# A change to a kernel

A Trainium2 kernel in raw Bass. Each change is traced through the code before it is run; then its result is given, and at the end why.

## The inputs

From the reference program:

~~~python
kernel_name = 'mk_adaln_ffn_d2_seqx_r8_0a114b'
~~~

The reference program's inputs, by name, type and shape:

~~~text
x: float32 [32, 32, 256]
cond_2048: float32 [32, 256]
L0_cond_b: float32 [256]
L0_ffn_attn_norm_w: float32 [256]
L0_ffn_q_w: float32 [2048, 256]
L0_ffn_k_w: float32 [512, 256]
L0_ffn_v_w: float32 [512, 256]
L0_ffn_o_w: float32 [256, 2048]
L0_ffn_q_norm_w: float32 [128]
L0_ffn_k_norm_w: float32 [128]
L0_ffn_ffn_norm_w: float32 [256]
L0_ffn_gate_w: float32 [8, 256]
L0_ffn_wg: float32 [8, 176, 256]
L0_ffn_wu: float32 [8, 176, 256]
L0_ffn_wd: float32 [8, 256, 176]
L1_cond_ada_w: float32 [256, 1536]
L1_cond_ada_b: float32 [1536]
L1_cond_qkv_w: float32 [256, 6144]
L1_cond_qkv_b: float32 [6144]
L1_cond_out_w: float32 [2048, 256]
L1_cond_out_b: float32 [256]
L1_cond_ffn_w1: float32 [256, 1024]
L1_cond_ffn_b1: float32 [1024]
L1_cond_ffn_w2: float32 [1024, 256]
L1_cond_ffn_b2: float32 [256]
L1_ffn_A: float32 [8, 64, 256]
L1_ffn_B: float32 [8, 256, 64]
L1_ffn_Wr: float32 [8, 256]
L1_ffn_br: float32 [8]
~~~

## The kernel

This version passes the check below. Parts that the changes do not touch are left out, as marked.

~~~python
from contextlib import ExitStack
import numpy as np
import concourse.bass as bass
from concourse import mybir
ALU = mybir.AluOpType
ACT = mybir.ActivationFunctionType
F32 = mybir.dt.float32
U32 = mybir.dt.uint32
F32R = mybir.dt.float32r
AX_X = mybir.AxisListType.X
P = 128
D = 256
DH = 128
DK = D // P
BATCH, SEQ = 32, 32
TOK = BATCH * SEQ
TILES = TOK // P
BT = P // SEQ
HQ, HKV = 16, 4
REP = HQ // HKV
BANK = 512
CHUNKS = TOK // BANK
CB = BANK // SEQ
CT = BANK // P
QKV0 = 2 * HKV * DH + HQ * DH
NPROJ = QKV0 // BANK
NE, INTER = 8, 176
EI = NE * INTER
MI = EI // P
GROUPS = HQ // 4
MLP = 4 * D
MM = MLP // P
RANK = 64
ER = NE * RANK
MR = ER // P
# ... lines 36 to 38 left out
WSLOTS = 6
RAWS = 4
STREAM = 3 * D
SS = 3
# ... lines 43 to 55 left out
def build_program(nc, x_tok, x_T, cond_T, cols, consts, rope_w, w_qkv0, w_o0, w_gate0, w_moe, w_ada,
                  w_attn1, w_ffn1, w_lora, w_r, out):
    with ExitStack() as ctx:
# ... lines 59 to 71 left out
        act_hi = sb("act_hi", [P, DK, TOK], F32R)
        act_lo = sb("act_lo", [P, DK, TOK], F32R)
# ... lines 74 to 82 left out
        bd = sb("bd", [P, 2, 16, BT, SEQ])
# ... lines 84 to 97 left out
        rt = sb("rt", [P, 10, TILES, NE])
        ridx = sb("ridx", [P, TILES, 8], U32)
        bst = sb("bst", [P, TILES, 8])
        ps = ctx.enter_context(nc.psum_tensor("ps", [P, 8, BANK], F32))
        comb_dram = nc.dram_tensor("comb_dram", [2, NE, TOK], F32, kind="Internal").ap()
        def c_(name, k=0, n=1):
            return col[:, COLS[name][0] + k:COLS[name][0] + k + n]
        def k_(name):
            return cst[:, CONSTS[name][0]:CONSTS[name][1]]
        ident = k_("ident")
# ... lines 108 to 112 left out
        hn = yT[:].rearrange("p m n -> p (m n)").rearrange("p (t n) -> p t n", t=TILES)
        attnT4 = attnT.rearrange("p (h b q) -> p h b q", h=HQ, b=BT)
        ropew = sm_e[:].rearrange("p h k -> p (h k)").rearrange("p (i d) -> p i d", i=4)
        wada = bd[:].rearrange("p r a b c -> p (r a b c)")[:, 0:DK * 6 * D].rearrange("p (m n) -> p m n", m=DK)
# ... lines 117 to 123 left out
        NQK = QKV0 - BANK
        NR = 5
        PAIR = 2
# ... lines 127 to 132 left out
        odd = scratch[:, 2 * SEQ + 4:2 * SEQ + 6]
        block_mask = scratch[:, 3 * SEQ:5 * SEQ].rearrange("p (s l) -> p s l", s=PAIR)
        raw_, qr, kn, r2, qkT, v0_ = carve([NR * BANK, NQK, BANK, BANK, NQK, 2 * BANK])
# ... lines 136 to 142 stand in the diff
        cb = cb_.rearrange("p (r n) -> p r n", r=3)
        qT1, kT1 = carve([4 * BANK, 4 * BANK])
        v1_ = work[:, 8 * BANK:16 * BANK]
# ... lines 146 to 154 left out
        cb1 = work[:, 0:4 * TOK].rearrange("p (r n) -> p r n", r=MR)
        h1 = bd[:].rearrange("p r a b c -> p (r a b c)").rearrange("p (r n) -> p r n", n=BANK)
        selT = work[:, 4 * TOK + 6 * BANK:5 * TOK + 6 * BANK]
# ... lines 158 to 195 left out
        s_combT_ready = sem("combT_ready")
        s_hm_ready = sem("hm_ready")
        s_hm_used = sem("hm_used")
        s_slice_lo = sem("slice_lo")
# ... lines 200 to 204 left out
        s_slice_hi = sem("slice_hi")
# ... lines 206 to 208 left out
        s_h2_hi = sem("h2_hi")
# ... lines 210 to 214 left out
        s_ada_mm = sem("ada_mm")
        s_bd_zero = sem("bd_zero")
# ... lines 217 to 232 left out
        s_s0 = sem("s0")
        s_qkT_in_psum = sem("qkT_in_psum")
        s_qkT_copied = sem("qkT_copied")
        s_pv0_copied = sem("pv0_copied")
        s_s0_shifted = sem("s0_shifted")
        s_e0 = sem("e0")
        s_hid_attn = sem("hid_attn")
        s_gsh = sem("gsh")
        s_gexp = sem("gexp")
        s_combT_psum = sem("combT_psum")
        s_moe_g = sem("moe_g")
        s_hu_ready = sem("hu_ready")
        s_sg_ready = sem("sg_ready")
        s_moe_u = sem("moe_u")
# ... lines 247 to 264 left out
        s_dve_chain = sem("dve_chain")
# ... lines 266 to 268 left out
        s_hm32 = sem("hm32")
# ... lines 270 to 276 left out
        s_hnT = sem("hnT")
        s_h2_f32 = sem("h2_f32")
        s_h2_ready = sem("h2_ready")
        s_hn_ready = sem("hn_ready")
        s_glog = sem("glog")
        s_comb = sem("comb")
# ... lines 283 to 300 left out
        QK = NPROJ - 1
        ORDER = (QK - 1, *range(QK - 1), QK)
        QK_BANK = (2, 3, 0, 1, 2)
        Y_FIRST, Y_REST = slice(0, 2), slice(2, TILES)
# ... lines 305 to 310 left out
        NM = CHUNKS * MI
        NF = CHUNKS * MM
        NL = CHUNKS * MR
        HD = DH // 2
        MOE = ([(m, c) for c in range(CHUNKS) for m in range(SS)]
               + [(m, c) for m in range(SS, MI - SS) for c in range(CHUNKS)]
# ... lines 317 to 322 stand in the diff
        def down_turn(f):
            return UNIT[f - SS, CHUNKS - 1] + 3
        Z_BEHIND = (4, 6, 8, 10)
# ... lines 326 to 338 left out
        def parts_of(n, f):
            if MI <= n < MI + MM:
                slot = SLICE_SLOT[f // 2]
                return tuple(w[:, slot, f % 2, :].rearrange("p (a b) -> p a b", b=P) for w in (w_hi, w_lo))
            return strm_hi[:, f % SS], strm_lo[:, f % SS]
        def conv_out(q, b, tiles):
# ... lines 345 to 347 left out
            dst = hid[rows].rearrange("p t (e s i c) -> p s c e i t", e=4, s=PAIR, c=2)
# ... lines 349 to 357 left out
        def _(sp):
# ... lines 359 to 374 left out
            def spread(dst, layer, m, width, done_sem, s=slice(0, TOK)):
                lo, at = m * P, 0
# ... lines 377 to 385 left out
                for e, at, n in parts:
                    sp.dma_start(dst[at:at + n, :], comb_dram[layer, e:e + 1, s].broadcast_to([n, s.stop - s.start])).then_inc(done_sem, 16)
# ... lines 388 to 421 left out
            for f in range(SS, MM + MR - 1):
                sp.wait_ge(s_slice_lo, MI + f - SS + 1)
                src = w_ffn1[f] if f < MM else w_lora[f - MM]
                sp.dma_start(raw_t[:, f % SS, 0:2 * D], src).then_inc(ld_slice[f % SS], 16)
            for c in range(CHUNKS):
                s = slice(c * BANK, (c + 1) * BANK)
                sp.wait_ge(s_selT_ready, c + 1)
                sp.dma_start(comb_dram[1, :, s], selT[0:NE, s]).then_inc(st_comb, 16)
# ... lines 430 to 438 left out
        def _(pool):
            G = nc.gpsimd
            done = [0]
            def link(ins):
                done[0] += 1
                ins.then_inc(s_pool_chain, 1)
                pool.wait_ge(s_pool_chain, done[0])
            def inv_root(dst, src, n, scale, eps, done_sem):
                link(G.tensor_scalar(dst, src, scale, eps, ALU.mult, ALU.add))
                G.tensor_tensor(dst, dst, half[:, 0:n], ALU.pow).then_inc(done_sem, 1)
# ... lines 449 to 452 left out
            def slice_lo(n, f, parts, last=True):
                pool.wait_ge(s_slice_hi, n + 1)
                hi, lo = parts_of(n, f)
                ins = G.tensor_tensor(flat(lo[:, 0:parts, :]), raw_t[:, f % SS, 0:parts * P],
                                      flat(f32(hi[:, 0:parts, :])), ALU.subtract)
                if last:
                    ins.then_inc(s_slice_lo, 1)
            link(G.memset(half[:], -0.5))
            pool.wait_ge(s_toep, BT)
            for i in range(NPROJ):
                piece_lo(i, raw0(i), i)
            def stats0(t):
                pool.wait_ge(s_squares, (4 * QK + 1) * t + 1)
                inv_root(stat[:, 8 + t:9 + t], stat[:, t:t + 1], 1, 1.0 / D, 1e-6, s_yrstd)
                r = stat[:, 8 + t:9 + t]
                pool.wait_ge(s_yrstd, t + 1)
                for a, n in ((0, HKV), (HKV, HQ)):
                    pool.wait_ge(s_squares, (4 * QK + 1) * t + 1 + HKV if a == 0 else (4 * QK + 1) * (t + 1))
                    if t >= 2:
                        pool.wait_ge(s_s0_taken, t - 1)
                        pool.wait_ge(s_roped, QK * (t - 1))
                    dst = nrt[:, t % 2, a:a + n]
                    link(G.tensor_scalar(dst, ssq[:, t % 2, a:a + n], r, r, ALU.mult, ALU.mult))
                    link(G.tensor_scalar(dst, dst, 1.0 / DH, 1e-6, ALU.mult, ALU.add))
                    link(G.tensor_tensor(dst, dst, half[:, 0:n], ALU.pow))
                    G.tensor_scalar(nrm[:, t % 2, a:a + n], dst, r, 1.0 if a == 0 else DH ** -0.5,
                                    ALU.mult, ALU.mult).then_inc(s_nrm_ready, 1)
# ... lines 480 to 492 stand in the diff
                G.tensor_tensor(act_lo[:, :, s], h2[:, :, s], f32(act_hi[:, :, s]),
                                ALU.subtract).then_inc(s_h2_ready, 1)
            def up_lo(f):
                slice_lo(f, f, 4)
            def down_part_lo(f):
# ... lines 498 to 516 stand in the diff
                    if n == down_turn(f):
                        down_part_lo(f)
                if n in PIECE_TURNS:
                    i = PIECE_TURNS.index(n)
                    piece_lo(NPROJ + i, raw_p[:, i % RAWS, :], i)
            def mod_lo(n, t, src, done_sem):
                pool.wait_ge(s_mod_hi, n + 1)
                G.tensor_tensor(act_lo[:, :, t * P:(t + 1) * P], src.rearrange("p (m n) -> p m n", m=DK),
                                f32(act_hi[:, :, t * P:(t + 1) * P]), ALU.subtract).then_inc(done_sem, 1)
            def rstd_ln(t):
# ... lines 527 to 531 left out
                link(G.tensor_scalar(r, bst[:, t, 7:8], 1.0, 1e-6, ALU.mult, ALU.add))
                link(G.tensor_tensor(r, r, half[:, 0:1], ALU.pow))
                G.tensor_scalar(stat[:, t:t + 1], bst[:, t, 6:7], r, -1.0, ALU.mult, ALU.mult).then_inc(s_lrstd, 1)
# ... lines 535 to 559 left out
            G.tensor_tensor(flat(strm_lo[:, MM % SS, 2:4, :]), raw_t[:, 0, 2 * D:3 * D],
                            flat(f32(strm_hi[:, MM % SS, 2:4, :])), ALU.subtract).then_inc(s_slice_lo, 1)
# ... lines 562 to 564 left out
        def _(act):
            A = nc.scalar.activation
            squares = [0]
            def square(src, n, total):
                if squares[0] >= 3:
                    act.wait_ge(s_squares, squares[0] - 2)
                A(junk[:, squares[0] % 3, 0:n], src, ACT.Square, accum_out=total).then_inc(s_squares, 1)
                squares[0] += 1
            def piece_hi(i, raw_slot, slot):
                act.wait_ge(ld_piece[raw_slot], 16 * ((i - NPROJ) // RAWS + 2))
                A(flat(w_hi[:, slot]), raw_p[:, raw_slot, :], ACT.Copy).then_inc(s_piece_hi, 1)
            def slice_hi(n, f, parts, last=True):
                uses = f // SS + 1 if n < MI else (MI - 1 - f % SS) // SS + 1 + f // SS + 1
                act.wait_ge(ld_slice[f % SS], 16 * uses)
                ins = A(flat(parts_of(n, f)[0][:, 0:parts, :]), raw_t[:, f % SS, 0:parts * P], ACT.Copy)
                if last:
                    ins.then_inc(s_slice_hi, 1)
            def down_part_hi(f):
                A(down_hi[:, f % SS, :], raw_t[:, f % SS, 2 * D:3 * D], ACT.Copy).then_inc(s_down_hi, 1)
# ... lines 584 to 587 left out
            act.dma_start(shifts[SEQ * (BT - 1):P, 0:run - SEQ], flat_w(BT - 1, run - SEQ)).then_inc(ld_shifts, 16)
            edge_w = bass.AP(tensor=cols.tensor, offset=cols.offset + (P - 1) * NCOLS + COLS["convw"][0] + SEQ,
                             ap=[[1, SEQ], [1, SEQ]])
            act.dma_start(shifts[SEQ * (BT - 1):P, run - SEQ:run], edge_w).then_inc(ld_shifts, 16)
            def piece0_hi(i):
                act.wait_ge(ld_piece[i] if i < RAWS else ld_late[i - RAWS], 16)
                A(flat(w_hi[:, i]), raw0(i), ACT.Copy).then_inc(s_piece_hi, 1)
            def take_conv(tiles):
                for q in range(PAIR):
                    for b in range(BT):
                        A(*conv_out(q, b, tiles), ACT.Copy).then_inc(s_y_act, 1)
            def take_y(t):
                act.wait_ge(s_ytok_T, t + 1)
                for m in range(DK):
                    A(act_hi[:, m, t * P:(t + 1) * P], ps[:, Y_BANK, m * P:(m + 1) * P], ACT.Copy,
                      scale=c_("anw", m)).then_inc(s_yhi, 1)
            def square_y(t):
                square(hid[:, t, :], D, stat[:, t:t + 1])
            def exp0(t):
                act.wait_ge(s_s0_shifted, t + 1)
                A(sm_e[:], sm_s[:], ACT.Exp).then_inc(s_e0, 1)
            def take_proj(t, k):
# ... lines 610 to 612 left out
                if k == NPROJ - 1:
# ... lines 614 to 616 left out
                    A(v0[:, t % 2, :], src, ACT.Copy, scale=stat[:, 8 + t:9 + t]).then_inc(s_v0_ready, 1)
# ... lines 618 to 620 left out
                if t >= 1:
                    act.wait_ge(s_roped, QK * (t - 1) + k if k else QK * t)
                A(raw[:, k, :], src, ACT.Copy).then_inc(s_raw_ready, 1)
                if k == 0 and t >= 1:
                    exp0(t - 1)
# ... lines 626 to 642 stand in the diff
            def norm_h(t):
                act.wait_ge(s_frstd, t + 1)
# ... lines 645 to 655 stand in the diff
                for b in range(BT):
                    act.wait_ge(s_pv0, BT * t + b + 1)
                    A(attnT4[:, :, b, :], ps[:, 4 + b, :].rearrange("p (h q) -> p h q", h=HQ),
                      ACT.Copy).then_inc(s_pv0_copied, 1)
# ... lines 660 to 664 left out
            take_y(0)
            square_y(0)
# ... lines 667 to 669 left out
            for s in range(TILES + 1):
                if s < TILES:
                    take_proj(s, 0)
                if s == TILES:
                    square_h(EARLY - 1)
# ... lines 675 to 684 stand in the diff
                        take_proj(s, k)
                if 1 <= s < TILES:
                    take_pv0(s - 1)
                if s < TILES:
                    for k in range(3, NPROJ):
                        take_proj(s, k)
                    take_qkT(s)
                if 2 <= s < TILES:
# ... lines 693 to 706 stand in the diff
                    act.wait_ge(s_hm_used, n - 1)
                A(hid_hi[:, n % 2, :], hm[:, n % 3, :], ACT.Copy).then_inc(s_hm_hi, 1)
            def gate(n):
# ... lines 710 to 733 stand in the diff
                        slice_hi(f, f, 4)
                    if n == down_turn(f):
                        act.wait_ge(s_hm_used, n - 2)
                        down_part_hi(f)
# ... lines 738 to 740 left out
            def apply1(t):
# ... lines 742 to 744 left out
                A(z[:, t % 2, :], xres[:, t, :], ACT.Identity, scale=stat[:, 32 + t:33 + t],
# ... lines 746 to 748 left out
            hidden_hi(NM - 1)
            def take_x1(t):
                act.wait_ge(s_zT, t + 1)
                src = ps[:, 6 + t % 2, 0:D].rearrange("p (m n) -> p m n", m=DK)
                A(xT[:, :, t * P:(t + 1) * P], src, ACT.Copy).then_inc(s_xT1_copied, 1)
            def mod_hi(n, t, src):
                act.wait_ge(s_mod, n + 1)
                A(act_hi[:, :, t * P:(t + 1) * P], src.rearrange("p (m n) -> p m n", m=DK),
                  ACT.Copy).then_inc(s_mod_hi, 1)
            def take_x2(t):
                act.wait_ge(s_x2T, t + 1)
                A(x2s_at(t), ps[:, (2 if t < CT else 4) + t % 2, 0:D], ACT.Copy).then_inc(s_x2s_copied, 1)
            def mod2_hi(t):
                mod_hi(TILES + t, t, mt2[:, t % 4, :])
            def take_proj1(u):
                j = UNITS[u][0]
                for k in range(12):
# ... lines 766 to 779 left out
                    if k < 8:
                        if k == 0 and u >= 1:
                            act.wait_ge(s_s1, u)
                        dst, b = (qT1, "bq") if k < 4 else (kT1, "bk")
                        h = k % 4
                        A(dst[:, h * BANK:(h + 1) * BANK], src, ACT.Identity,
                          bias=c_(b, 4 * j + h)).then_inc(s_q1_copied, 1)
                    else:
                        if k == 8 and u >= 2:
                            act.wait_ge(s_pv1, 4 * (u - 1))
                        A(v1[:, u % 2, k - 8, :], src, ACT.Copy).then_inc(s_q1_copied, 1)
# ... lines 791 to 810 left out
            def last_piece():
                i = NP1 - 1
                used_sem, count = piece_free(i)
# ... lines 814 to 816 left out
            for u in range(U):
# ... lines 818 to 832 left out
                for i in TAKEN[u]:
                    used_sem, count = piece_free(i) if i >= WSLOTS else (s_hm_used, NM)
# ... lines 835 to 911 left out
        def _(dve):
# ... lines 913 to 931 left out
            for r in range(4):
# ... lines 933 to 935 left out
                dst = toep[:, i].rearrange("p i m s l -> p (i m) s l")
# ... lines 937 to 942 left out
            def y_lo(t):
                dve.wait_ge(s_yhi, DK * (t + 1))
                s = slice(t * P, (t + 1) * P)
                for m in range(DK):
                    V.scalar_tensor_tensor(act_lo[:, m, s], ps[:, Y_BANK, m * P:(m + 1) * P], c_("anw", m),
                                           f32(act_hi[:, m, s]), ALU.mult, ALU.subtract).then_inc(s_ylo, 1)
# ... lines 949 to 953 left out
            for i in range(4):
                V.tensor_tensor(tables[:, i, :], k_("cos" if i % 2 == 0 else "sin"), ropew[:, i, :],
                                ALU.mult).then_inc(s_tables_ready, 1)
            dve.wait_ge(s_tables_ready, 4)
            V.tensor_copy(ident_r[:], ident).then_inc(s_mask_ready, 1)
            V.tensor_copy(causal_r[:], k_("causal")).then_inc(s_mask_ready, 1)
            def rope(t):
                for k in range(QK):
                    m = QK * t + k
                    at = (k + 1) % QK
                    dve.wait_ge(s_raw_ready, QK * t + at + 1)
                    src = raw[:, at, :]
                    i = 0
                    if k == 0 and t >= 1:
                        dve.wait_ge(s_qkT_in_psum, QK * t)
# ... lines 969 to 977 left out
                    halves = "p h (x d) -> p h x d"
# ... lines 979 to 988 left out
            def softmax0_tail(t):
                softmax_ratio(s_e0, t + 1)
                if t >= 1:
                    dve.wait_ge(s_pv0, BT * t)
                V.transpose(flat(pT[:]), flat(sm_e[:])).then_inc(s_bd0, 1)
            def softmax1_tail(u):
# ... lines 995 to 997 left out
                for b in range(BT):
                    rows = slice(SEQ * b, SEQ * (b + 1))
                    V.transpose(bd[rows, u % 2, :, b, :], sm_e[rows]).then_inc(s_bd1, 1)
            def softmax0_head(t):
                dve.wait_ge(s_nrm_ready, 2 * t + 2)
                dve.wait_ge(s_s0, t + 1)
                V.tensor_tensor(sm_s[:], ps[:, 4, :].rearrange("p (h k) -> p h k", h=HQ),
                                over(nrm[:, t % 2, HKV:HKV + HQ], SEQ), ALU.mult).then_inc(s_s0_taken, 1)
                dve.wait_ge(s_s0_taken, t + 1)
                link(V.tensor_reduce(sm_m[:], sm_s[:], AX_X, ALU.max))
                V.tensor_tensor(sm_s[:], sm_s[:], over(sm_m[:], SEQ), ALU.subtract).then_inc(s_s0_shifted, 1)
# ... lines 1009 to 1015 stand in the diff
                dve.wait_ge(s_squares, (4 * QK + 1) * t + 1)
                V.tensor_tensor(hid[:, t, :], ps[:, 7, 0:D], hid[:, t, :], ALU.add).then_inc(s_hid_attn, 1)
            for s in range(TILES):
# ... lines 1019 to 1022 left out
                if s == 0:
                    dve.wait_ge(s_ada_mm, 1)
                    V.tensor_tensor(ada[:], ps[:, 4, 0:NADA * BATCH].rearrange("p (n b) -> p n b", n=NADA),
                                    over(c_("adab", 0, NADA), BATCH), ALU.add).then_inc(s_ada_ready, 1)
                    dve.wait_ge(s_ada_ready, 1)
                    for i in (DK, 4 * DK):
                        link(V.tensor_scalar(ada[:, i:i + DK, :], ada[:, i:i + DK, :], 1.0, None, ALU.add))
                if s < TILES - 1:
                    y_lo(s + 1)
# ... lines 1032 to 1042 stand in the diff
                    link(V.tensor_tensor(rt[:, 0, g], logits, rep(bias, g.stop - g.start), ALU.add))
                    src = rt[:, 0, g]
                link(V.tensor_reduce(bst[:, g, 0], src, AX_X, ALU.max))
                return V.tensor_tensor(rt[:, 1, g], src, over(bst[:, g, 0], NE), ALU.subtract)
            def probs_value(g):
                link(V.tensor_reduce(bst[:, g, 1], rt[:, 2, g], AX_X, ALU.add))
                link(V.reciprocal(bst[:, g, 2], bst[:, g, 1]))
                link(V.tensor_tensor(rt[:, 3, g], rt[:, 2, g], over(bst[:, g, 2], NE), ALU.mult))
                for t in range(g.start, g.stop):
                    ins = V.max(rt[:, 4, t, :], rt[:, 3, t, :])
                link(ins)
            def probs_index(g):
                for t in range(g.start, g.stop):
                    ins = V.max_index(ridx[:, t, :], rt[:, 4, t, :], rt[:, 3, t, :])
                link(ins)
# ... lines 1058 to 1069 stand in the diff
                link(V.reciprocal(bst[:, g, 4], bst[:, g, 3]))
                link(V.tensor_tensor(rt[:, 6, g], rt[:, 4, g], over(bst[:, g, 4], NE), ALU.mult))
                link(one_hot(rt[:, 7, g], 0, g))
                link(one_hot(rt[:, 8, g], 1, g))
# ... lines 1074 to 1080 stand in the diff
                dve.wait_ge(s_hu_ready, n + 1)
                if m < SS and c == 1:
                    dve.wait_ge(ld_cb_second[m], 32)
                else:
                    dve.wait_ge(ld_cb[m % SS], 32 * (m // SS + 1))
                if n >= 3:
                    dve.wait_ge(s_hm_ready, n - 2)
                V.tensor_tensor(hm[:, n % 3, :], hu[:, n % 2, :], cb[:, m % SS, c * BANK:(c + 1) * BANK],
                                ALU.mult).then_inc(s_hm32, 1)
            def weigh_lo(n):
                dve.wait_ge(s_hm_hi, n + 1)
                V.tensor_tensor(hid_lo[:, n % 2, :], hm[:, n % 3, :], f32(hid_hi[:, n % 2, :]),
                                ALU.subtract).then_inc(s_hm_ready, 1)
            def weigh(n):
                weigh_hi(n)
                weigh_lo(n)
            def residual1(a):
                c = 2 * a // CT
                dve.wait_ge(s_hm_used, (UNIT[MI - 1, 0] + 1, NM)[c])
# ... lines 1100 to 1106 left out
            def ln_apply(dst, src, t, r, done_sem):
                V.tensor_scalar(dst, src, bst[:, t, 6:7], stat[:, r + t:r + t + 1], ALU.subtract,
                                ALU.mult).then_inc(done_sem, 1)
            def modulate(src, n, t, dst, ring, scale, shift, done_sem):
                four = "p (m b l) -> p m b l"
                b4 = slice(BT * t, BT * (t + 1))
                m4 = dst.rearrange(four, m=DK, b=BT)
                if t >= ring:
                    dve.wait_ge(done_sem, t - ring + 1)
                link(V.tensor_tensor(m4, src.rearrange(four, m=DK, b=BT),
                                     over(ada[:, scale * DK:(scale + 1) * DK, b4], SEQ), ALU.mult))
                V.tensor_tensor(m4, m4, over(ada[:, shift * DK:(shift + 1) * DK, b4], SEQ), ALU.add).then_inc(s_mod, 1)
            def ln1_stats(t):
                dve.wait_ge(s_x1_ready, t // 2 + 1)
                ln_stats(xres[:, t, :], t, s_lnst)
# ... lines 1122 to 1140 stand in the diff
                        dve.wait_ge(ld_xtok, 16)
                    t2 = slice(2 * n - 8, 2 * n - 6)
                    V.tensor_tensor(xres[:, t2, :], xres[:, t2, :], hid[:, t2, :], ALU.add).then_inc(s_xh, 1)
                if n == NM - 2:
# ... lines 1145 to 1147 left out
                if n == NM - 1:
                    residual1(1)
                    ln1_stats(2)
                weigh_lo(n)
# ... lines 1152 to 1176 left out
            def add_out(u):
                j, c = UNITS[u]
                dve.wait_ge(s_out1, 4 * (u + 1))
                for m in range(DK):
                    dst, src = yT[:, m, c * BANK:(c + 1) * BANK], ps[:, 6 + m, :]
                    if j == 0:
                        ins = V.tensor_copy(dst, src)
                    else:
                        ins = V.tensor_tensor(dst, src, dst, ALU.add)
                    ins.then_inc(s_acc1, 1)
# ... lines 1187 to 1311 left out
        def _(pe):
# ... lines 1313 to 1315 left out
            def split_mm(dst, terms, start=True, stop=True, **flags):
                for i, (ah, al, bh, bl) in enumerate(terms):
                    mm(dst, ah, bh, start=start and i == 0, stop=False, **flags)
                    mm(dst, ah, bl, start=False, stop=False, **flags)
                    last = mm(dst, al, bh, start=False, stop=stop and i == len(terms) - 1, **flags)
                return last
# ... lines 1322 to 1324 left out
            for m in range(DK):
                for g in range(PAIR):
                    for r in range(2):
                        at = r * BANK // 2
                        for q in range(2 * PAIR):
                            c, s = divmod(q, PAIR)
                            pick = ident.rearrange("p (g s i c) -> p g s c i", g=PAIR, s=PAIR, c=2)[:, g, s, c]
                            dst = ps[SEQ * q:SEQ * (q + 1), 4 + PAIR * m + g, at:at + BANK // 2]
# ... lines 1333 to 1347 left out
            def conv_taken(rounds):
                pe.wait_ge(s_y_act, PAIR * BT * rounds)
                pe.wait_ge(s_y_dve, PAIR * BT * rounds)
            def keep_warm(n, bank, at=0):
                for _ in range(n):
                    nc.tensor.transpose(ps[:, bank, at:at + P], ident, ident)
            def turn_y(t):
                conv_taken(1 if t < Y_FIRST.stop else 2)
                if t >= 1:
                    pe.wait_ge(s_qkT_copied, QK * (t - 1) + 2)
# ... lines 1358 to 1360 left out
            def proj(t, ks):
                for k in ks:
# ... lines 1363 to 1366 left out
                    if k >= 4:
                        pe.wait_ge(s_squares, (4 * QK + 1) * t + 1 + 4 * (k - 3))
# ... lines 1369 to 1371 left out
            def turn_qk(t, ks):
                for k in ks:
                    f = QK * t + k
                    pe.wait_ge(s_roped, f + 1)
                    if k < 3:
                        pe.wait_ge(s_squares, (4 * QK + 1) * t + 1 + 4 * (k + 3))
                    elif k == 3:
                        pe.wait_ge(s_v0_ready, t + 1)
                    else:
                        pe.wait_ge(s_qkT_copied, QK * t + 1)
                    for h in range(4):
                        last = nc.tensor.transpose(ps[:, QK_BANK[k], h * DH:(h + 1) * DH],
                                                   qr[:, k * BANK + h * DH:k * BANK + (h + 1) * DH], ident)
                    last.then_inc(s_qkT_in_psum, 1)
            def scores0(t):
# ... lines 1387 to 1389 left out
                if t >= 1:
                    pe.wait_ge(s_s0_taken, t)
                    pe.wait_ge(s_pv0_copied, BT * t)
                mm(ps[:, 4, :].rearrange("p (h k) -> p h k", h=HQ), ident_r[:], rep(causal_r[:], HQ),
                   start=True, stop=False, **flags)
                pe.wait_ge(s_qkT_copied, QK * (t + 1))
                for h in range(HQ):
                    for b in range(BT):
                        q = h * P + b * SEQ
                        k = HQ * P + (h // REP) * P + b * SEQ
                        last = mm(ps[b * SEQ:(b + 1) * SEQ, 4, h * SEQ:(h + 1) * SEQ], qkT[:, q:q + SEQ],
                                  qkT[:, k:k + SEQ], start=False, stop=True, **flags)
                last.then_inc(s_s0, 1)
# ... lines 1403 to 1408 stand in the diff
                    for b in range(BT):
                        rows = slice(SEQ * b, SEQ * (b + 1))
                        last = mm(ps[:, 4 + b, j * P:(j + 1) * P], v0[rows, t % 2, j * DH:(j + 1) * DH],
                                  pT[rows, REP * j:REP * (j + 1), :].rearrange("p h q -> p (h q)"),
# ... lines 1413 to 1439 stand in the diff
                last.then_inc(s_glog, 1)
            turn_y(0)
            for s in range(TILES + 1):
                if s < TILES:
                    proj(s, range(NPROJ - 2 if s >= 1 else NPROJ))
                if s == 0:
# ... lines 1446 to 1448 left out
                        for m in range(DK):
                            last = mm(ps[:, 4, n * BATCH:(n + 1) * BATCH], wada[:, m, n * P:(n + 1) * P], cond[:, m, :],
                                      start=(m == 0), stop=(m == DK - 1))
# ... lines 1452 to 1475 stand in the diff
                if s < TILES:
                    if s == 0:
                        turn_qk(0, range(QK - 1))
# ... lines 1479 to 1508 stand in the diff
                if c == 0:
                    pe.wait_ge(s_down_lo, m + 1)
                elif m == 0:
                    pe.wait_ge(s_combT_ready, CHUNKS)
                for t in range(CT):
                    last = split_mm(ps[:, 2 * c + t // 2, (t % 2) * D:(t % 2 + 1) * D],
                                    [(hid_hi[:, n % 2, t * P:(t + 1) * P], hid_lo[:, n % 2, t * P:(t + 1) * P],
                                      down_hi[:, m % SS, :], down_lo[:, m % SS, :])],
                                    start=(m == 0 and t % 2 == 0), stop=(m == MI - 1), skip_group_check=True)
                last.then_inc(s_hm_used, 1)
            def turn_z(t):
# ... lines 1520 to 1522 left out
                    pe.wait_ge(s_xT1_copied, t - 1)
                for m in range(DK):
                    nc.tensor.transpose(ps[:, 4 + t % 2, m * P:(m + 1) * P], z[:, t % 2, m * P:(m + 1) * P], ident)
# ... lines 1526 to 1542 stand in the diff
                    turn_z(1)
            def proj1(u):
                j, c = UNITS[u]
                s = slice(c * BANK, (c + 1) * BANK)
                pe.wait_ge(s_xn1_ready, CT * (c + 1))
                for k in range(12):
# ... lines 1549 to 1567 left out
                    split_mm(ps[:, n % 2, :], terms).then_inc(s_proj1, 1)
# ... lines 1569 to 1582 left out
            def pv1(u, h):
                n = 4 * u + h
                if h == 0:
                    pe.wait_ge(s_q1_copied, 12 * (u + 1))
                    pe.wait_ge(s_bd1, BT * (u + 1))
# ... lines 1588 to 1658 left out
            def ffn_down(n):
# ... lines 1660 to 1665 left out
                hi, lo = parts_of(MI + m, m)
# ... lines 1667 to 1745 left out
            def lora_up(n):
# ... lines 1747 to 1755 left out
                f, part = (MM, DK) if m == MR - 1 else (MM + m, 0)
# ... lines 1757 to 1789 left out
        np.tile(causal, (BT, 1)), np.tile(np.arange(NE), (P, 1))], axis=1).astype(np.float32)
# ... lines 1791 to 1838 left out
~~~

## The check

Each version is built for the chip and then run in the instruction-level simulator with its race detector on. The run must end, and the outputs must be finite and agree with the reference within bounds. A version can fail by a data race, a semaphore race, a deadlock, NaN or inf, wrong values, a read of memory that it has not written, or a refusal by the build. The simulator fills memory that was never written with NaN and refuses most reads of bytes that still belong to an earlier tile.

## Change 1, to the kernel above

~~~diff
--- before.py
+++ after.py
@@ -136,7 +136,7 @@
         raw = raw_.rearrange("p (r n) -> p r n", r=NR)
         v0 = v0_.rearrange("p (r n) -> p r n", r=2)
         h2_, cmbT, sg_, hu_, hm_, cb_ = carve([DK * TOK, TOK, 2 * BANK, 2 * BANK, 3 * BANK, 3 * TOK])
-        h2 = h2_.rearrange("p (m n) -> p m n", m=DK)
+        h2 = bd[:].rearrange("p r a b c -> p (r a b c)")[:, 0:DK * TOK].rearrange("p (m n) -> p m n", m=DK)
         hu = hu_.rearrange("p (r n) -> p r n", r=2)
         sg = sg_.rearrange("p (r n) -> p r n", r=2)
         hm = hm_.rearrange("p (r n) -> p r n", r=3)
@@ -317,6 +317,11 @@
                + [(m, c) for c in range(CHUNKS) for m in range(MI - SS, MI)])
         UNIT = {mc: n for n, mc in enumerate(MOE)}
         EARLY = TILES - 1
+        COMB_BANK = (6, 3)
+        H_BANK = (5, 5, 5, 5, 5, 6, 2, 2)
+        ROUTED = (slice(0, CT), slice(CT, EARLY - 1), slice(EARLY - 1, TILES))
+        def up_banks(n):
+            return ((0, 1), (2, 4))[n] if n < 2 else (4 + 2 * (n % 2), 5 + 2 * (n % 2))
         PIECE_TURNS = (9, 11, 13, 15)
         def up_turn(f):
             return UNIT[f - SS, CHUNKS - 1] + 1
@@ -480,13 +485,6 @@
             def rstd_h(t):
                 pool.wait_ge(s_hsq, t + 1)
                 inv_root(stat[:, 24 + t:25 + t], stat[:, 16 + t:17 + t], 1, 1.0 / D, 1e-6, s_frstd)
-            for t in range(TILES):
-                stats0(t)
-                if t >= 2:
-                    rstd_h(t - 2)
-                if t == 0:
-                    pool.wait_ge(s_ada_mm, 1)
-                    G.memset(bd[:], 0.0).then_inc(s_bd_zero, 1)
             def h2_lo(t):
                 s = slice(t * P, (t + 1) * P)
                 pool.wait_ge(s_h2_hi, t + 1)
@@ -498,19 +496,27 @@
                 pool.wait_ge(s_down_hi, f + 1)
                 G.tensor_tensor(down_lo[:, f % SS, :], raw_t[:, f % SS, 2 * D:3 * D], f32(down_hi[:, f % SS, :]),
                                 ALU.subtract).then_inc(s_down_lo, 1)
+            for t in range(TILES):
+                stats0(t)
+                if t >= 2:
+                    rstd_h(t - 2)
+                if t >= CT:
+                    h2_lo(t - CT)
+                    if t < CT + SS:
+                        up_lo(t - CT)
             rstd_h(EARLY - 1)
-            h2_lo(0)
-            h2_lo(1)
-            up_lo(0)
+            h2_lo(4)
+            h2_lo(5)
             down_part_lo(0)
-            for t in range(2, EARLY):
-                h2_lo(t)
-            for f in range(1, SS):
-                up_lo(f)
-                down_part_lo(f)
+            h2_lo(6)
+            down_part_lo(1)
+            down_part_lo(2)
             rstd_h(EARLY)
             h2_lo(EARLY)
             for n in range(NM):
+                if n == SS + CT:
+                    pool.wait_ge(s_glog, TILES)
+                    G.memset(bd[:], 0.0).then_inc(s_bd_zero, 1)
                 for f in range(SS, MI):
                     if n == up_turn(f):
                         up_lo(f)
@@ -626,17 +632,6 @@
                 at = 4 * k
                 for h in range(4):
                     square(src[:, h * DH:(h + 1) * DH], DH, ssq[:, t % 2, at + h:at + h + 1])
-            def take_qkT(t):
-                if t >= 1:
-                    act.wait_ge(s_s0, t)
-                for k in range(QK):
-                    f = QK * t + k
-                    act.wait_ge(s_qkT_in_psum, f + 1)
-                    A(qkT[:, k * BANK:(k + 1) * BANK], ps[:, QK_BANK[k], :], ACT.Copy).then_inc(s_qkT_copied, 1)
-                    if k == 3 and t + 1 < TILES:
-                        take_y(t + 1)
-                if t + 1 < TILES:
-                    square_y(t + 1)
             def square_h(t):
                 act.wait_ge(s_hid_attn, t + 1)
                 A(hn[:, t, :], hid[:, t, :], ACT.Square, accum_out=stat[:, 16 + t:17 + t]).then_inc(s_hsq, 1)
@@ -645,11 +640,34 @@
                 A(hn[:, t, :], hid[:, t, :], ACT.Copy, scale=stat[:, 24 + t:25 + t]).then_inc(s_hn_ready, 1)
             def h2_hi(t):
                 s = slice(t * P, (t + 1) * P)
-                act.wait_ge(s_h2_f32, t + 1)
+                act.wait_ge(s_h2_f32, t - CT + 1)
                 A(act_hi[:, :, s], h2[:, :, s], ACT.Copy).then_inc(s_h2_hi, 1)
-            def route_exp(g, count):
+            def take_h(t):
+                s = slice(t * P, (t + 1) * P)
+                act.wait_ge(s_hnT, t + 1)
+                for dst in (h2, act_hi):
+                    for m in range(DK):
+                        ins = A(dst[:, m, s], ps[:, H_BANK[t], m * P:(m + 1) * P], ACT.Copy, scale=c_("fnw", m))
+                ins.then_inc(s_h2_hi, 1)
+            def route_exp(i):
+                g, count = ROUTED[i], i + 1
                 act.wait_ge(s_gsh, count)
                 A(rt[:, 2, g], rt[:, 1, g], ACT.Exp).then_inc(s_gexp, 1)
+            def take_qkT(t):
+                if t >= 1:
+                    act.wait_ge(s_s0, t)
+                for k in range(QK):
+                    f = QK * t + k
+                    act.wait_ge(s_qkT_in_psum, f + 1)
+                    A(qkT[:, k * BANK:(k + 1) * BANK], ps[:, QK_BANK[k], :], ACT.Copy).then_inc(s_qkT_copied, 1)
+                    if k == 0 and t >= CT:
+                        take_h(t - CT)
+                    if k == 2 and CT <= t < CT + SS:
+                        slice_hi(t - CT, t - CT, 4)
+                    if k == 3 and t + 1 < TILES:
+                        take_y(t + 1)
+                if t + 1 < TILES:
+                    square_y(t + 1)
             def take_pv0(t):
                 if t >= 1:
                     act.wait_ge(s_o0_head, HQ * t)
@@ -675,10 +693,9 @@
                     norm_h(EARLY - 2)
                     exp0(s - 1)
                     norm_h(EARLY - 1)
-                    h2_hi(0)
-                    h2_hi(1)
+                    h2_hi(4)
+                    h2_hi(5)
                     act.wait_ge(s_proj0, NPROJ * TILES)
-                    slice_hi(0, 0, 4)
                     down_part_hi(0)
                 if s < TILES:
                     for k in range(1, 3):
@@ -693,14 +710,10 @@
                     square_h(s - 2)
                 if 3 <= s < TILES:
                     norm_h(s - 3)
-            h2_hi(2)
+            h2_hi(6)
+            route_exp(0)
             take_pv0(TILES - 1)
-            for t in range(3, EARLY):
-                h2_hi(t)
-            route_exp(slice(0, EARLY), 1)
-            for f in range(1, SS):
-                slice_hi(f, f, 4)
-                down_part_hi(f)
+            route_exp(1)
             def hidden_hi(n):
                 act.wait_ge(s_hm32, n + 1)
                 if n >= 2:
@@ -710,24 +723,29 @@
                 act.wait_ge(s_moe_g, n + 1)
                 if n >= 2:
                     act.wait_ge(s_hu_ready, n - 1)
-                A(sg[:, n % 2, :], ps[:, 4 + 2 * (n % 2), :], ACT.Silu).then_inc(s_sg_ready, 1)
+                A(sg[:, n % 2, :], ps[:, up_banks(n)[0], :], ACT.Silu).then_inc(s_sg_ready, 1)
             def take_combT(c):
                 act.wait_ge(s_combT_psum, CT * (c + 1))
-                A(cmbT[0:NE, c * BANK:(c + 1) * BANK], ps[0:NE, 2 + c, :], ACT.Copy).then_inc(s_combT_ready, 1)
+                A(cmbT[0:NE, c * BANK:(c + 1) * BANK], ps[0:NE, COMB_BANK[c], :], ACT.Copy).then_inc(s_combT_ready, 1)
+            gate(0)
+            gate(1)
+            down_part_hi(1)
+            down_part_hi(2)
+            take_combT(0)
             square_h(EARLY)
-            take_combT(0)
-            gate(0)
+            gate(2)
+            hidden_hi(0)
             norm_h(EARLY)
-            gate(1)
+            hidden_hi(1)
             h2_hi(EARLY)
-            route_exp(slice(EARLY, TILES), 2)
-            gate(2)
-            for n in range(1, NM):
-                if n >= 3:
-                    gate(n)
-                if n == 3:
+            hidden_hi(2)
+            route_exp(2)
+            for n in range(3, NM):
+                gate(n)
+                if n == 4:
                     take_combT(1)
-                hidden_hi(n - 1)
+                if n >= 4:
+                    hidden_hi(n - 1)
                 for f in range(SS, MI):
                     if n == up_turn(f):
                         act.wait_ge(s_moe_u, n)
@@ -1009,7 +1027,7 @@
             def to_h2(t):
                 dve.wait_ge(s_hnT, t + 1)
                 s = slice(t * P, (t + 1) * P)
-                V.tensor_tensor(h2[:, :, s], ps[:, t % 3, 0:D].rearrange("p (m n) -> p m n", m=DK),
+                V.tensor_tensor(h2[:, :, s], ps[:, H_BANK[t], 0:D].rearrange("p (m n) -> p m n", m=DK),
                                 over(c_("fnw", 0, DK), P), ALU.mult).then_inc(s_h2_f32, 1)
             def add_h(t):
                 dve.wait_ge(s_o0_head, HQ * (t + 1))
@@ -1032,11 +1050,10 @@
                 if s >= 1:
                     add_h(s - 1)
             softmax0_head(TILES - 1)
-            to_h2(0)
-            to_h2(1)
+            to_h2(4)
+            to_h2(5)
             softmax0_tail(TILES - 1)
-            for t in range(2, EARLY):
-                to_h2(t)
+            to_h2(6)
             def shifted(logits, bias, g=slice(0, TILES)):
                 src = logits
                 if bias is not None:
@@ -1058,12 +1075,16 @@
                 link(V.tensor_copy(rt[:, 5, g], ridx[:, g]))
             def one_hot(dst, k, g=slice(0, TILES)):
                 return V.tensor_tensor(dst, rep(k_("iota"), g.stop - g.start), over(rt[:, 5, g, k], NE), ALU.is_equal)
-            def route0(g, count):
-                dve.wait_ge(s_glog, g.stop)
+            def route_shift(i):
+                g = ROUTED[i]
+                dve.wait_ge(s_glog, max(g.stop, EARLY - 1))
                 src = ps[:, 3, g.start * NE:g.stop * NE].rearrange("p (t e) -> p t e", e=NE)
                 shifted(src, None, g).then_inc(s_gsh, 1)
-                dve.wait_ge(s_gexp, count)
-                probs_value(g)
+            def route_probs(i):
+                dve.wait_ge(s_gexp, i + 1)
+                probs_value(ROUTED[i])
+            def route_pick(i):
+                g = ROUTED[i]
                 probs_index(g)
                 link(V.tensor_tensor(bst[:, g, 3], rt[:, 4, g, 0], rt[:, 4, g, 1], ALU.add))
                 link(V.tensor_scalar(bst[:, g, 3], bst[:, g, 3], 1e-9, None, ALU.add))
@@ -1074,7 +1095,20 @@
                 link(V.tensor_tensor(rt[:, 7, g], rt[:, 7, g], over(rt[:, 6, g, 0], NE), ALU.mult))
                 link(V.tensor_tensor(rt[:, 8, g], rt[:, 8, g], over(rt[:, 6, g, 1], NE), ALU.mult))
                 V.tensor_tensor(rt[:, 9, g], rt[:, 7, g], rt[:, 8, g], ALU.add).then_inc(s_comb, 1)
-            route0(slice(0, EARLY), 1)
+            def gated_up(n):
+                dve.wait_ge(s_sg_ready, n + 1)
+                dve.wait_ge(s_moe_u, n + 1)
+                if n >= 2:
+                    dve.wait_ge(s_hm32, n - 1)
+                V.tensor_tensor(hu[:, n % 2, :], sg[:, n % 2, :], ps[:, up_banks(n)[1], :], ALU.mult).then_inc(s_hu_ready, 1)
+            route_shift(0)
+            route_probs(0)
+            route_shift(1)
+            route_pick(0)
+            gated_up(0)
+            gated_up(1)
+            route_probs(1)
+            route_pick(1)
             add_h(EARLY)
             def weigh_hi(n):
                 m, c = MOE[n]
@@ -1122,19 +1156,18 @@
             def ln1_modulate(t):
                 dve.wait_ge(s_zT, t + 1)
                 modulate(ps[:, 4 + t % 2, 0:D], t, t, mt[:, t % 2, :], 2, 1, 0, s_xn1_ready)
-            for n in range(NM):
-                dve.wait_ge(s_sg_ready, n + 1)
-                dve.wait_ge(s_moe_u, n + 1)
-                if n >= 2:
-                    dve.wait_ge(s_hm32, n - 1)
-                V.tensor_tensor(hu[:, n % 2, :], sg[:, n % 2, :], ps[:, 5 + 2 * (n % 2), :], ALU.mult).then_inc(s_hu_ready, 1)
-                if n == 0:
-                    to_h2(EARLY)
-                if n == 1:
-                    route0(slice(EARLY, TILES), 2)
-                    weigh(0)
-                if n < 1:
-                    continue
+            weigh_hi(0)
+            weigh_hi(1)
+            weigh_lo(0)
+            gated_up(2)
+            to_h2(EARLY)
+            weigh_lo(1)
+            weigh(2)
+            route_shift(2)
+            route_probs(2)
+            route_pick(2)
+            for n in range(3, NM):
+                gated_up(n)
                 weigh_hi(n)
                 if 4 <= n < 4 + CT:
                     if n == 4:
@@ -1403,6 +1436,10 @@
             def pv0(t):
                 pe.wait_ge(s_v0_ready, t + 1)
                 pe.wait_ge(s_bd0, t + 1)
+                if t >= CT:
+                    pe.wait_ge(s_h2_hi, t - CT + 1)
+                if t == TILES - 1:
+                    pe.wait_ge(s_h2_f32, 2)
                 if t >= 1:
                     pe.wait_ge(s_hid_attn, t)
                 for j in range(HKV):
@@ -1413,27 +1450,70 @@
                                   start=True, stop=True)
                         if j == HKV - 1:
                             last.then_inc(s_pv0, 1)
+            def turn_h(t):
+                pe.wait_ge(s_hn_ready, t + 1)
+                if 1 <= t <= CT:
+                    pe.wait_ge(s_h2_hi, t)
+                if t == EARLY:
+                    pe.wait_ge(s_sg_ready, 2)
+                for m in range(DK):
+                    last = nc.tensor.transpose(ps[:, H_BANK[t], m * P:(m + 1) * P], hn[:, t, m * P:(m + 1) * P], ident)
+                last.then_inc(s_hnT, 1)
+            def halves(slice_parts, part, s):
+                hi, lo = slice_parts
+                return [(hi[:, part + k, :], lo[:, part + k, :], act_hi[:, k, s], act_lo[:, k, s]) for k in range(DK)]
+            def moe_up(n):
+                m, c = MOE[n]
+                s = slice(c * BANK, (c + 1) * BANK)
+                if c == 0:
+                    pe.wait_ge(s_slice_lo, m + 1)
+                if m == 0:
+                    pe.wait_ge(s_h2_ready, CT * (c + 1))
+                if n == 1:
+                    pe.wait_ge(s_h2_f32, 3)
+                if n == 2:
+                    pe.wait_ge(s_hu_ready, 2)
+                if n == 3:
+                    pe.wait_ge(s_combT_ready, 1)
+                if n >= 4:
+                    pe.wait_ge(s_sg_ready, n - 1)
+                g, u = up_banks(n)
+                split_mm(ps[:, g, :], halves(parts_of(m, m), 0, s)).then_inc(s_moe_g, 1)
+                if n == 1:
+                    pe.wait_ge(s_pv0_copied, BT * (TILES - 1) + 1)
+                if n == 3:
+                    pe.wait_ge(s_hid_attn, TILES)
+                if n >= 4:
+                    pe.wait_ge(s_hu_ready, n - 1)
+                if n == 4:
+                    turn_comb(1)
+                split_mm(ps[:, u, :], halves(parts_of(m, m), DK, s)).then_inc(s_moe_u, 1)
+            def turn_comb(c):
+                pe.wait_ge(s_comb, (1, len(ROUTED))[c])
+                for t in range(CT):
+                    nc.tensor.transpose(ps[0:NE, COMB_BANK[c], t * P:(t + 1) * P], rt[:, 9, c * CT + t, :],
+                                        ident).then_inc(s_combT_psum, 1)
             TURNS = ((0,), (1, 2), (3,), ())
             def oproj(t):
                 pe.wait_ge(s_pv0_copied, BT * (t + 1))
                 for h in range(HQ):
                     mm(ps[:, 7, 0:D], attnT[:, h * P:(h + 1) * P], wo0[:, h, :], start=(h == 0),
                        stop=(h == HQ - 1)).then_inc(s_o0_head, 1)
+                    if h == 1 and t + 1 >= CT and t + 1 < TILES:
+                        turn_h(t + 1 - CT)
+                    if t == TILES - 1 and h == 6:
+                        turn_comb(0)
                     if t + 1 < TILES and h % REP == REP - 1:
                         turn_qk(t + 1, TURNS[h // REP])
                         if h // REP == 2 and t + 2 < TILES:
                             turn_y(t + 2)
                     if t + 1 < TILES and h == HQ - 3:
                         turn_qk(t + 1, (QK - 1,))
-            def turn_h(t):
-                pe.wait_ge(s_hn_ready, t + 1)
-                if t >= 3:
-                    pe.wait_ge(s_h2_f32, t - 2)
-                for m in range(DK):
-                    last = nc.tensor.transpose(ps[:, t % 3, m * P:(m + 1) * P], hn[:, t, m * P:(m + 1) * P], ident)
-                last.then_inc(s_hnT, 1)
             def logits0(t):
-                pe.wait_ge(s_h2_f32, t + 1)
+                if t < CT:
+                    pe.wait_ge(s_h2_hi, t + 1)
+                else:
+                    pe.wait_ge(s_h2_f32, t - CT + 1)
                 for m in range(DK):
                     last = mm(ps[:, 3, t * NE:(t + 1) * NE], h2[:, m, tokens(t)], gate_w[:, m, :],
                               start=(m == 0), stop=(m == DK - 1))
@@ -1452,24 +1532,20 @@
                     last.then_inc(s_ada_mm, 1)
                 if s == TILES:
                     pe.wait_ge(ld_small, 48)
-                    for t in range(3):
-                        turn_h(t)
-                    keep_warm(16, 5)
-                    for t in range(3, 5):
-                        turn_h(t)
-                    for t in range(2):
+                    turn_h(4)
+                    turn_h(5)
+                    for t in range(CT):
                         logits0(t)
-                    keep_warm(8, 5)
+                    moe_up(0)
+                    turn_h(6)
+                    logits0(4)
+                    logits0(5)
                 if s >= 1:
                     if s == 1:
                         pe.wait_ge(ld_o0, 16)
                     pv0(s - 1)
                     if s == TILES:
-                        logits0(2)
-                        for t in range(5, EARLY):
-                            turn_h(t)
-                        for t in range(3, EARLY):
-                            logits0(t)
+                        moe_up(1)
                     if s < TILES:
                         proj(s, (NPROJ - 2, NPROJ - 1))
                     oproj(s - 1)
@@ -1479,30 +1555,6 @@
                         turn_y(1)
                         turn_qk(0, (QK - 1,))
                     scores0(s)
-            def halves(slice_parts, part, s):
-                hi, lo = slice_parts
-                return [(hi[:, part + k, :], lo[:, part + k, :], act_hi[:, k, s], act_lo[:, k, s]) for k in range(DK)]
-            def moe_up(n):
-                m, c = MOE[n]
-                s = slice(c * BANK, (c + 1) * BANK)
-                if c == 0:
-                    pe.wait_ge(s_slice_lo, m + 1)
-                if m == 0:
-                    pe.wait_ge(s_h2_ready, CT * (c + 1))
-                if n >= 2:
-                    pe.wait_ge(s_sg_ready, n - 1)
-                split_mm(ps[:, 4 + 2 * (n % 2), :], halves(parts_of(m, m), 0, s)).then_inc(s_moe_g, 1)
-                if n == 1:
-                    turn_h(EARLY)
-                    pe.wait_ge(s_hid_attn, TILES)
-                if n >= 2:
-                    pe.wait_ge(s_hu_ready, n - 1)
-                split_mm(ps[:, 5 + 2 * (n % 2), :], halves(parts_of(m, m), DK, s)).then_inc(s_moe_u, 1)
-            def turn_comb(c):
-                pe.wait_ge(s_comb, c + 1)
-                for t in range(CT):
-                    nc.tensor.transpose(ps[0:NE, 2 + c, t * P:(t + 1) * P], rt[:, 9, c * CT + t, :],
-                                        ident).then_inc(s_combT_psum, 1)
             def moe_down(n):
                 m, c = MOE[n]
                 pe.wait_ge(s_hm_ready, n + 1)
@@ -1526,17 +1578,20 @@
                 for m in range(DK):
                     last = nc.tensor.transpose(ps[:, 6 + t % 2, m * P:(m + 1) * P], xres[:, t, m * P:(m + 1) * P], ident)
                 last.then_inc(s_zT, 1)
-            turn_comb(0)
-            for n in range(NM + 2):
+            moe_up(2)
+            moe_down(0)
+            turn_h(EARLY)
+            moe_down(1)
+            pe.wait_ge(s_gsh, 2)
+            logits0(EARLY - 1)
+            logits0(EARLY)
+            moe_up(3)
+            moe_down(2)
+            moe_up(4)
+            for n in range(5, NM + 2):
                 if n < NM:
                     moe_up(n)
-                if n == 1:
-                    logits0(EARLY)
-                if n == 3:
-                    turn_comb(1)
-                    moe_down(0)
-                if n >= 3:
-                    moe_down(n - 2)
+                moe_down(n - 2)
                 if n == NM:
                     pe.wait_ge(s_hu_ready, NM)
                     turn_z(0)
~~~

### Trace

1. The diff, in order.
- `h2` moves from `work` to the first DK*TOK = 2048 floats of `bd` (2*16*4*32 = 4096 per partition). The carve keeps its `h2_` hole.
- New tables: `COMB_BANK` (6,3), `H_BANK` (5,5,5,5,5,6,2,2), `ROUTED` (tiles 0-3, 4-5, 6-7), `up_banks`.
- Pool: the stats loop gains `h2_lo(t-CT)` and `up_lo`. The `bd` memset moves to n == 7, behind `s_glog` 8.
- ACT: `take_h` fills `h2` and `act_hi` for tiles 0-3 inside `take_qkT`. `slice_hi` 0-2 also moves there. The tail is reordered.
- DVE: `to_h2` keeps tiles 4-7. Routing is split three ways, `gated_up` is pulled out, and the tail is reordered.
- PE: `turn_h`, `turn_comb(0)` and `moe_up` 0-1 move into the attention loop and its last turn. New waits appear in `pv0`, and the two `keep_warm` calls at s == TILES go.

2. Does `h2` in `bd` overwrite `wada`, or lose data to the memset? `wada` spans 3072 floats and is read by the ada matmuls at s = 0. `take_h` waits `s_hnT`, raised by later PE transposes, and matmuls complete in program order according to the Trainium skill. On the memset side, the readers are `logits0` (covered by `pool.wait_ge(s_glog, TILES)`), ACT `h2_hi` (Pool waited on `s_h2_hi` 8 in `h2_lo(7)`), and Pool's own subtracts. For the last, `up_lo(3)` at n = 4 waits on `s_slice_hi`. ACT raises that after `s_moe_u` 4, and `moe_up(3)` waited `s_h2_ready` 8, so all the reads are complete before n = 7.

3. Counts. `s_h2_hi` is raised by `take_h` 0-3 and then `h2_hi` 4-7, so tile t means t+1. `s_h2_f32` counts tiles 4-7 as 1-4, which agrees with `t - CT + 1`. `logits0(t)` uses `s_h2_hi` for t < 4 and the shifted count after. In `take_h` only the last of four ACT copies increments; ACT is a strict FIFO, and that increment covers the earlier copies.

4. Bank 5 in the loop. `pv0` writes banks 4-7. `oproj(3)` waits `s_pv0_copied` 16, and at h = 1 `turn_h(0)` writes bank 5; `oproj(6)` issues `turn_h(3)`. `pv0(4)` waits `s_h2_hi` 1 and `pv0(7)` waits 4, so each tile is read before bank 5 is rewritten. At s = 8 `turn_h(4)` waits `s_h2_hi` 4. `turn_h(5)` uses bank 6, copied by ACT before `oproj(6)`. `pv0(7)` then waits `s_h2_f32` 2, closing both reads.

5. Banks 0-3 at the end. `scores0(7)` waited `s_qkT_copied` 40, so ACT has left 0-3 before `moe_up(0)` (0,1), `turn_h(6)` (2) and the logits (3). `moe_up(1)` writes 2 after `s_h2_f32` 3, and 4 after `s_pv0_copied` 29, the first block of tile 7. `turn_h(7)` returns to bank 2 behind `s_sg_ready` 2. `logits0(6)` reopens bank 3 only after `s_gsh` 2. `turn_comb(1)` takes it after `s_comb` 3, which follows DVE's last read, and `moe_down(3)` waits `s_combT_ready` 2.

6. Banks 4-7 in the expert phase. `moe_up(2)` on 4,5 waits `s_hu_ready` 2, so bank 4 of n = 1 has been read. `turn_comb(0)` writes 6 at h = 6 of `oproj(7)` after every copy of tile 7. `moe_up(3)` waits `s_combT_ready` 1 for bank 6 and `s_hid_attn` 8 for bank 7. `moe_up(4)` waits for sg and hu at 3, `moe_up(5)` for 4.

7. Work aliases. `cb` slot 2 is exactly `v0` (floats 8704-9728). Its DMA follows `take_combT(0)`, and `turn_comb(0)` follows `pv0(7)` on PE. `sg` and `hu` lie on `qr`, whose transposes precede `moe_up(0)`. `hm` covers `kn`, `r2` and part of `qkT`, all finished earlier.

8. Could the attention loop lock? At t = 4 Pool runs `stats0(4)`, then `rstd_h(2)`, then waits for `take_h(0)`. ACT reaches that in `take_qkT(4)`, and PE issued `turn_h(0)` at h = 1, before `turn_qk(4)` at h = 3. `norm_h(0)` ran at the end of ACT's s = 3. Tile 1: `norm_h(1)` ends ACT's s = 4 and `turn_h(1)` sits in PE's s = 5. Last: `norm_h(3)` at s = 6 feeds `turn_h(3)` at s = 7.

9. Could the tail lock? DVE passes `route_shift(0)` at `s_glog` 6, raised before `pv0(7)`. ACT's `route_exp(0)` then frees `take_pv0(7)`, which lets `moe_up(1)` finish. `route_shift(1)` precedes `route_exp(1)`, and `route_pick(0)` precedes `gated_up(0)`, so `turn_comb(0)` is served. `add_h(7)` follows; `hidden_hi(0)` only needs `gate(2)` and `weigh_hi(0)`. `moe_down(0)` needs `weigh_lo(0)`, then `turn_h(7)` needs `norm_h(7)`, which is before `hidden_hi(1)`. `to_h2(7)`, `weigh(2)` and logits 6-7 give `s_comb` 3 for `moe_up(4)`.

10. First loop trips: ACT n = 3 has only `gate(3)`. At n = 4 `gate(4)` needs the first half of `moe_up(4)`, issued before `turn_comb(1)`. `take_combT(1)` then feeds `ld_cb_second` for `weigh_hi(3)`, ahead of `hidden_hi(3)`. `up_turn(3)` = 4 lies inside the loop starting at 3.

11. Removed wait: `slice_hi(0)` used to stand behind `s_proj0` 48; now slices 0-2 run during tiles 4-6. Is `strm_hi` or `strm_lo` shared with something the projections read? The allocation and the SP loads of the first slices are left out. The wait remains in front of `down_part_hi(0)`. `slice_hi` still waits `ld_slice`, and down parts 0-2 read the same loaded slots, with `down_lo` still after. This remains open.

12. `act_hi` and `act_lo` reuse: tile t-4 was consumed by `proj(t-4)` long before `s_hnT`, on the same PE queue. `bd` zero consumers are in unprinted lines; the printed use is `softmax1_tail`, much later.

13. Operands: `take_h` reads PSUM and scales by a [P,1] pointer, legal for ACT; the Pool additions touch only SBUF. The riskiest new access is bank 5 shared by `pv0` and `turn_h`, closed by `pe.wait_ge(s_h2_hi, t - CT + 1)`. The uncertainty is step 11's unseen storage. The forecast is a pass.

Verdict before the run: it passes the check (chance of passing: 77 in 100).

### Result

The version passed the check. It also gave the right result on a Trainium2 chip.

## Why change 1 passed

A near version failed with a data race:

~~~text
PsumBankConflict: PSUM bank conflict (core 0): DVE READ(ps) and the earlier PE WRITE(ps) both use PSUM bank 3, partitions 0-31, and nothing orders them: the earlier instruction is PE instruction #1430 and engine DVE is only synchronized with PE instructions through #1426.
Prior Instruction I-5332 :  PE Matmult out=[dt.float32@ps_set+1576:[[4096, 128], [1, 8]]] in=[dt.float32@gate_w_set+8:[[16, 128], [1, 8]], dt.float32@bd_set+1664:[[4096, 128], [1, 128]]] start_tensor_calc=False stop_tensor_calc=True tile_size=(128, 128) tile_position=(0, 0)  update:S[glog]++1
[cut]
~~~

From that version to this one:

~~~diff
--- before.py
+++ after.py
@@ -320,5 +320,5 @@
         COMB_BANK = (6, 3)
         H_BANK = (5, 5, 5, 5, 5, 6, 2, 2)
-        ROUTED = (slice(0, CT), slice(CT, EARLY), slice(EARLY, TILES))
+        ROUTED = (slice(0, CT), slice(CT, EARLY - 1), slice(EARLY - 1, TILES))
         def up_banks(n):
             return ((0, 1), (2, 4))[n] if n < 2 else (4 + 2 * (n % 2), 5 + 2 * (n % 2))
@@ -1078,5 +1078,5 @@
             def route_shift(i):
                 g = ROUTED[i]
-                dve.wait_ge(s_glog, g.stop)
+                dve.wait_ge(s_glog, max(g.stop, EARLY - 1))
                 src = ps[:, 3, g.start * NE:g.stop * NE].rearrange("p (t e) -> p t e", e=NE)
                 shifted(src, None, g).then_inc(s_gsh, 1)
@@ -1546,5 +1546,4 @@
                     pv0(s - 1)
                     if s == TILES:
-                        logits0(6)
                         moe_up(1)
                     if s < TILES:
@@ -1584,4 +1583,6 @@
             turn_h(EARLY)
             moe_down(1)
+            pe.wait_ge(s_gsh, 2)
+            logits0(EARLY - 1)
             logits0(EARLY)
             moe_up(3)
~~~

Bank 3 is the tight place. All logits share it, and DVE reads earlier tiles' logits while PE still has tiles to write. The rule is the Trainium skill's PSUM page: two engines may not access one bank and quadrant at once, even in different columns.

Two waits keep them apart. `dve.wait_ge(s_glog, max(g.stop, EARLY - 1))` makes 6 the threshold for `route_shift(0)` and `route_shift(1)`, so the logits of tiles 0 to 5 are all written before either read. `pe.wait_ge(s_gsh, 2)` holds `logits0(EARLY - 1)` and `logits0(EARLY)` until both reads are done. `route_shift(2)` waits for 8.

In the near version `route_shift(0)` waited only for `g.stop`, which is 4. The message's write lands at 1576 = 3*512 + 5*8, so it is the second matmul of `logits0(5)`. DVE was synchronized only through #1426, likely the end of `turn_h(6)`, which `to_h2(6)` waits for. The reader must be `route_shift(0)`: `route_shift(1)` there waits for 7, which comes after `logits0(5)`.

Raising that threshold to 6 alone would not have sufficed. `logits0(6)` needed only `s_h2_f32` 3, raised before `route_shift(0)` in DVE's order, so it could still meet the read (not run). That fits its move behind `s_gsh` and the move of the second cut of `ROUTED` from 7 to 6, since `route_shift(1)` can then no longer wait for tile 6.

The trace in hindsight. Steps 5 and 9 decided it: `logits0(6)` reopens bank 3 "only after `s_gsh` 2", and `route_shift(0)` passes "at `s_glog` 6". Step 13 named bank 5 as riskiest; its closing line holds, but the near version broke on bank 3.

Step 9 is too brief in "`hidden_hi(0)` only needs `gate(2)` and `weigh_hi(0)`": `take_combT(0)` and `square_h(EARLY)` stand before `gate(2)` on ACT, the latter behind `s_hid_attn` 8. `add_h(EARLY)` comes before `weigh_hi(0)` on DVE, so no cycle follows.

Step 11 rested on left-out lines, as did step 7's `cb` DMA and step 12's `bd` zero consumers; the pass settles those doubts for this run. The remaining counts recompute.

To carry over. When a PSUM bank is filled tile by tile by PE and another engine starts reading part of it early, check that the reader waits for every write already released to that bank, not just its own tiles, and that later writes wait for the read.
